# A change to a kernel

A Trainium2 kernel in Tile for eight cores. Each change is traced through the code before it is run; then its result is given, and at the end why.

## The inputs

From the reference program:

~~~python
kernel_name = 'mk_macaron_d1_jaxref_r4_f77b80'
~~~

The reference program's inputs, by name, type and shape, before any split over the cores:

~~~text
L0_attn_x: bfloat16 [2, 4096, 256]
L0_attn_Wq: bfloat16 [256, 256]
L0_attn_bq: bfloat16 [256]
L0_attn_Wk: bfloat16 [256, 256]
L0_attn_bk: bfloat16 [256]
L0_attn_Wv: bfloat16 [256, 256]
L0_attn_bv: bfloat16 [256]
L0_attn_Wo: bfloat16 [256, 256]
L0_attn_bo: bfloat16 [256]
L0_ffn_mix_kernel: bfloat16 [3, 256]
L0_ffn_W1: bfloat16 [9, 256, 64]
L0_ffn_b1: bfloat16 [9, 64]
L0_ffn_W2: bfloat16 [9, 64, 256]
L0_ffn_b2: bfloat16 [9, 256]
L0_ffn_Wo1: bfloat16 [256, 64]
L0_ffn_bo1: bfloat16 [64]
L0_ffn_Wo2: bfloat16 [64, 9]
L0_ffn_bo2: bfloat16 [9]
L0_ffn_gamma: bfloat16 [256]
L0_ffn_beta: bfloat16 [256]
~~~

## The kernel

This version passes the check below.

~~~python
import concourse.bass as bass
from concourse import mybir
from concourse.libnrt import PhysicalAddress, get_dma_mask_from_physical, logical_to_physical_core_id
BF = mybir.dt.bfloat16
F32 = mybir.dt.float32
F16 = mybir.dt.float16
I32 = mybir.dt.int32
ACT = mybir.ActivationFunctionType
OP = mybir.AluOpType
AX = mybir.AxisListType
EPS = 1e-5
LCOL = 256 + 257
def input_shard_spec():
    return {}
def _peer(arm, dst_rank):
    lg = arm.logical
    return logical_to_physical_core_id(lg - lg % 8 + dst_rank, 0, trn_type="TRN2")
def _masks(arm, ranks, n=4):
    taken = 0
    res = []
    for rk in ranks:
        pd = _peer(arm, rk)
        free = get_dma_mask_from_physical(arm.pa.phys, pd) & ~taken
        m = [e for e in range(16) if free >> e & 1][:n]
        assert len(m) == n, (rk, m)
        mask = sum(1 << e for e in m)
        taken |= mask
        res.append((mask, PhysicalAddress.from_phys(pd)))
    return res
def kernel(tc, ins, outs):
    nc = tc.nc
    with tc.sbuf_pool(name="cst", bufs=1) as cst, \
            tc.sbuf_pool(name="wk", bufs=4) as wk, \
            tc.sbuf_pool(name="pp", bufs=4) as ppool, \
            tc.psum_pool(name="ps", bufs=1) as psw:
        _body(tc, nc, ins, outs[0], cst, wk, ppool, psw)
class _Op:
    def __init__(self, eng, dur, alloc=(), free=(), need=(), sets=()):
        self.ways = list(zip(eng, dur)) if isinstance(eng, tuple) else [(eng, dur)]
        self.alloc, self.free, self.need, self.sets = alloc, free, need, sets
def _schedule(gens, caps, events, start):
    free = {e: start for e in ("PE", "DVE", "ACT", "Pool")}
    rel = {t: [0.0] * n for t, n in caps.items()}
    live = []
    for prio, t0, gen in gens:
        live.append([prio, t0, gen, next(gen), None])
    def lag(g, e):
        return 0.0 if g[4] is None or g[4] == e == "PE" else 0.13 if g[4] == e else 0.2
    while live:
        best = None
        for g in live:
            prio, t, gen, op, _ = g
            if any(n not in events for n in op.need):
                continue
            for n in op.need:
                t = max(t, events[n])
            ok = True
            for tag in op.alloc:
                back = [v for v in rel[tag] if v is not None]
                if not back:
                    ok = False
                    break
                t = max(t, min(back) + 0.15)
            if not ok:
                continue
            _, t, e, dur = min((max(t + lag(g, e), free[e]) + d + (BIAS if e == "DVE" else 0), max(t + lag(g, e), free[e]), e, d) for e, d in op.ways)
            key = (round(t * 10), prio)
            if best is None or key < best[0]:
                best = (key, t, g, e, dur)
        assert best is not None, [(g[0], g[3].ways, [n for n in g[3].need if n not in events], g[3].alloc) for g in live]
        _, t, g, eng, dur = best
        prio, _, gen, op, _ = g
        end = t + dur
        free[eng] = end
        ids = []
        for tag in op.alloc:
            k = min((v, i) for i, v in enumerate(rel[tag]) if v is not None)[1]
            ids.append((tag, k))
            rel[tag][k] = None
        for tag, k in op.free:
            rel[tag][k] = end
        for n, d in op.sets:
            events[n] = end + d
        try:
            nxt = gen.send(ids if len(op.ways) == 1 else (eng, ids))
        except StopIteration:
            live.remove(g)
            continue
        g[1], g[3], g[4] = end, nxt, eng
    return free
def _drain(gen):
    n = 0
    try:
        op = next(gen)
        while True:
            n += 1
            ids = [(t, n % CAPS[t]) for t in op.alloc]
            op = gen.send(ids if len(op.ways) == 1 else (op.ways[0][0], ids))
    except StopIteration:
        pass
def _body(tc, nc, ins, out, cst, wk, ppool, psw):
    x = ins["L0_attn_x"]
    V, S, G, T = nc.vector, nc.scalar, nc.gpsimd, nc.tensor
    D = nc.sync
    def ct(shape, dt, name):
        return cst.tile(shape, dt, name=name)
    sched = tc.manual_schedule(engines={mybir.EngineType.Pool, mybir.EngineType.DVE, mybir.EngineType.PE, mybir.EngineType.Activation, mybir.EngineType.SP})
    sched.__enter__()
    warm = ct([1, 1], F32, "warm")
    V.memset(warm[:], 0.0)
    hL = ct([128, 9, 2], F16, "hL")
    hR = ct([128, 9, 2], F16, "hR")
    V.memset(hL[:], 0.0)
    V.memset(hR[:], 0.0)
    S.activation(warm[:], warm[:], ACT.Tanh)
    pid = nc.partition_id()
    b = (pid >> 2).with_bounds(min_val=0, max_val=1)
    r = (pid & 3).with_bounds(min_val=0, max_val=3)
    xsb = ct([128, 8, 256], BF, "xsb")
    xv = x[:, :, :].rearrange("b (j r p) d -> p b j r d", r=4, p=128)
    hx = ct([16, 256], BF, "hx")
    xc = x[:, :, :].rearrange("b (c q) d -> (b c) q d", q=512)
    def load_x(lo, hi):
        D.dma_start(out=xsb[:, lo:hi, :], in_=xv[:, bass.ds(b, 1), lo:hi, bass.ds(r, 1), :])
    kmb = ct([128, 3, 2], BF, "kmb")
    w1 = ct([128, 2, 640], BF, "w1")
    wo2b = ct([65, 9], BF, "wo2b")
    bo1b = ct([64, 1], BF, "bo1b")
    w2 = ct([128, 5, 256], BF, "w2")
    b1b = ct([128, 5], BF, "b1b")
    gb = ct([128, 2, 256], BF, "gb")
    bob = ct([128, 256], BF, "bob")
    wq = ppool.tile([128, 2, 256], BF, name="wq", tag="P3", bufs=1)
    wkx = ct([128, 2, 257], BF, "wkx")
    bqb = ct([128, 2], BF, "bqb")
    wv = ppool.tile([128, 2, 256], BF, name="wv", tag="P2", bufs=1)
    wo = ppool.tile([128, 2, 256], BF, name="wo", tag="P1", bufs=1)
    bvb = ct([128, 2], BF, "bvb")
    V.memset(w2[64:128, 4, :], 0.0)
    A = nc.scalar
    W1 = ins["L0_ffn_W1"]
    W2 = ins["L0_ffn_W2"]
    B1i = ins["L0_ffn_b1"]
    bc = lambda t: t.rearrange("(o d) -> o d", o=1).broadcast_to([128, 256])
    A.dma_start(out=kmb[:], in_=ins["L0_ffn_mix_kernel"].rearrange("t (h f) -> f t h", h=2))
    load_x(0, 2)
    A.dma_start(out=w1[:, :, 512:576], in_=ins["L0_ffn_Wo1"].rearrange("(h f) m -> f h m", h=2))
    A.dma_start(out=w1[:, :, 576:640], in_=W1[8].rearrange("(h f) m -> f h m", h=2))
    for h in range(2):
        A.dma_start(out=w1[:, h, 0:512].rearrange("f (p m) -> f p m", p=8), in_=W1[0:8, h * 128:(h + 1) * 128, :].rearrange("p f m -> f p m"))
    ql = ((r * 128 + 511) & 511).with_bounds(min_val=0, max_val=511)
    qr = ((r * 128 + 128) & 511).with_bounds(min_val=0, max_val=511)
    c0 = b * 8
    cl = (c0 + ((r + 3) >> 2)).with_bounds(min_val=0, max_val=9)
    cr = (c0 + ((r + 1) >> 2)).with_bounds(min_val=0, max_val=9)
    D.dma_start(out=hx[1:8, :], in_=xc[bass.ds(cl, 7), bass.ds(ql, 1), :])
    D.dma_start(out=hx[0:1, :], in_=xc[bass.ds(c0, 1), bass.ds(ql, 1), :])
    D.dma_start(out=hx[8:15, :], in_=xc[bass.ds(cr, 7), bass.ds(qr, 1), :])
    D.dma_start(out=hx[15:16, :], in_=xc[bass.ds(c0 + 7, 1), bass.ds(qr, 1), :])
    load_x(2, 8)
    D.dma_start(out=bo1b[:], in_=ins["L0_ffn_bo1"].rearrange("(m o) -> m o", o=1))
    D.dma_start(out=wo2b[0:64, :], in_=ins["L0_ffn_Wo2"][:, :])
    D.dma_start(out=wo2b[64:65, :], in_=ins["L0_ffn_bo2"].rearrange("(o p) -> o p", o=1))
    for c in range(4):
        D.dma_start(out=w2[:, c, :], in_=W2[0:8, 16 * c:16 * c + 16, :].rearrange("p m d -> m p d"))
        D.dma_start(out=b1b[:, c:c + 1], in_=B1i[0:8, 16 * c:16 * c + 16].rearrange("p m -> m p"))
    D.dma_start(out=w2[0:64, 4, :], in_=W2[8])
    D.dma_start(out=b1b[0:64, 4:5], in_=B1i[8:9].rearrange("c m -> m c"))
    D.dma_start(out=w2[64:73, 4, :], in_=ins["L0_ffn_b2"][:, :])
    D.dma_start(out=gb[:, 0, :], in_=bc(ins["L0_ffn_gamma"]))
    D.dma_start(out=gb[:, 1, :], in_=bc(ins["L0_ffn_beta"]))
    D.dma_start(out=wo[:], in_=ins["L0_attn_Wo"].rearrange("(h k) e -> k h e", h=2))
    D.dma_start(out=wv[:], in_=ins["L0_attn_Wv"].rearrange("(h k) e -> k h e", h=2))
    D.dma_start(out=bvb[:], in_=ins["L0_attn_bv"].rearrange("(h k) -> k h", h=2))
    D.dma_start(out=bob[:], in_=bc(ins["L0_attn_bo"]))
    D.dma_start(out=wq[:], in_=ins["L0_attn_Wq"].rearrange("(h k) e -> k h e", h=2))
    D.dma_start(out=wkx[:, :, 0:256], in_=ins["L0_attn_Wk"].rearrange("(h k) e -> k h e", h=2))
    D.dma_start(out=wkx[:, :, 256:257], in_=ins["L0_attn_bk"].rearrange("(h k o) -> k h o", h=2, o=1))
    D.dma_start(out=bqb[:], in_=ins["L0_attn_bq"].rearrange("(h k) -> k h", h=2))
    onb = ct([128, 128], BF, "onb")
    V.memset(onb[:], 1.0)
    idb = ct([128, 128], BF, "idb")
    idh = ct([128, 128], F16, "idh")
    G.affine_select(out=idb[:], in_=onb[:], pattern=[[-1, 128]], compare_op=OP.is_equal, fill=0.0, base=0, channel_multiplier=1)
    mhalf = ct([128, 8], F32, "mhalf")
    V.memset(mhalf[:], -0.5)
    vt = ct([16, 4], F32, "vt")
    V.memset(vt[:], 1.0)
    G.affine_select(out=vt[:], in_=vt[:], pattern=[[100, 4]], compare_op=OP.not_equal, fill=0.0, base=0, channel_multiplier=1)
    G.affine_select(out=vt[:], in_=vt[:], pattern=[[100, 4]], compare_op=OP.not_equal, fill=0.0, base=-315, channel_multiplier=1)
    ramp = ct([128, 9], F32, "ramp")
    for p in range(9):
        V.memset(ramp[:, p:p + 1], float(2 ** (8 - p)))
    t32 = [ct([128, 128], F32, f"t32{i}") for i in range(NS)]
    hkb = [ct([128, 640], BF, f"hkb{i}") for i in range(NS)]
    for i in range(NS):
        G.memset(t32[i][64:128, :], 1.0)
        V.memset(hkb[i][:, 576:640], 0.0)
    V.tensor_copy(idh[:], idb[:])
    valid = ct([16, 1], F32, "valid")
    kmf = ct([128, 6], F32, "kmf")
    dg = ct([128, 6, 128], BF, "dg")
    wo2 = ct([128, 9], F32, "wo2")
    bo1 = ct([64, 1], F32, "bo1")
    gh = ct([128, 256], BF, "gh")
    bh = ct([128, 256], F32, "bh")
    xT = ct([128, 2, 8, 130], F16, "xT")
    xT2 = ct([128, 2, 8, 130], F16, "xT2")
    edge = [ct([128, 2, 2], F16, f"edge{g}") for g in range(8)]
    x1 = ct([128, 8, 256], F32, "x1")
    x2 = ct([128, 8, 256], F32, "x2")
    rla = ct([128, 8], F32, "rla")
    rall = ct([128, 8, 8], F32, "rall")
    stair = ppool.tile([128, 896], BF, name="stair", tag="a0", bufs=1)
    msk = ct([128, 4, 128], BF, "msk")
    eall = ct([128, 8, 32], F16, "eall")
    mine = [ct([128, LCOL], BF, f"mine{i}") for i in range(8)]
    every = [ct([128, 4, LCOL], BF, f"every{i}") for i in range(8)]
    qT = [ct([128, 2, 128], BF, f"qT{i}") for i in range(8)]
    orx = [ct([128, 8, 256], BF, f"orx{i}") for i in range(8)]
    osb = [o[:, 0, :] for o in orx]
    orx2 = [nc.dram_tensor(f"orx2_{i}", [128, 8, 256], BF) for i in range(8)]
    V.memset(wo2[:], 0.0)
    for g in range(8):
        V.memset(mine[g][:, 512:513], 1.0)
    B1 = ppool.tile([128, 640], BF, name="B1", tag="a2", bufs=1)
    G.memset(B1[:], 0.0)
    onf = ppool.tile([128, 128], F32, name="onf", tag="P4", bufs=1)
    nob = ct([128, 128], BF, "nob")
    G.memset(onf[:], 1.0)
    G.memset(nob[:], -1.0)
    V.tensor_copy(kmf[:], kmb[:].rearrange("f t h -> f (t h)"))
    for i in range(6):
        V.tensor_scalar(dg[:, i, :], idb[:], kmf[:, i:i + 1], None, op0=OP.mult)
    def consts2b():
        yield _Op("DVE", 0.15, need=("dwo2",), sets=(("wo2", 0.2),))
        V.tensor_copy(bo1[:], bo1b[:])
        V.tensor_copy(wo2[0:65, :], wo2b[:])
    def consts3():
        yield _Op("Pool", 0.9)
        G.affine_select(out=stair[:].rearrange("p (a c) -> p a c", c=128), in_=onb[:].unsqueeze(1).broadcast_to([128, 7, 128]), pattern=[[128, 7], [1, 128]], compare_op=OP.is_ge, fill=0.0, base=-384, channel_multiplier=-1)
        for kt in range(4):
            yield _Op("Pool", 0.23, sets=((("msk", kt), 0.2),))
            G.tensor_copy(msk[:, kt, :], stair[:, bass.ds((r + (3 - kt)) * 128, 128)])
    def copy(e, out, in_):
        (S.copy if e == "ACT" else V.tensor_copy if e == "DVE" else G.tensor_copy)(out, in_)
    AD = ("ACT", "DVE")
    def pt(w, shape, dt=F32, name="w"):
        return psw.tile(shape, dt, name=name, tag=f"b{w[1]}", bufs=1)
    def ln_stats(srcs, parts, name, need=(), shift=None):
        n = len(srcs)
        mv = wk.tile([128, n, 2], F32, name=name + "mv", tag="mv", bufs=16)
        sts = []
        for i, s in enumerate(srcs):
            yield _Op("DVE", 0.335, need=need)
            st = wk.tile([128, 6], F32, name=name + "st", tag="st", bufs=16)
            V.bn_stats(st[:parts], s)
            sts.append(st)
        yield _Op("DVE", 0.075 * n)
        for i in range(n):
            V.bn_aggr(mv[:parts, i, :], sts[i][:parts])
        yield _Op("DVE", 0.07)
        rs = wk.tile([128, n], F32, name=name + "rs", tag="rs", bufs=16)
        V.tensor_scalar(rs[:parts], mv[:parts, :, 1], EPS, None, op0=OP.add)
        if shift is not None:
            yield _Op("DVE", 0.07)
            nm = wk.tile([128, n], F32, name=name + "nm", tag="nmn", bufs=16)
            V.tensor_scalar(nm[:parts], mv[:parts, :, 0], -1.0, None, op0=OP.mult)
        yield _Op("Pool", 0.345 + 0.16 * n)
        G.tensor_tensor(rs[:parts], rs[:parts], mhalf[:parts, :n], op=OP.pow)
        if shift is None:
            return rs, mv
        yield _Op("Pool", 0.15)
        nb = wk.tile([128, n], F32, name=name + "nb", tag="nb", bufs=16)
        G.tensor_scalar(nb[:parts], rs[:parts], nm[:parts, 0:1], shift, op0=OP.mult, op1=OP.add)
        return rs, nb
    def halo1():
        rs, mv = yield from ln_stats([hx[:]], 16, "h", need=("dhx",))
        yield _Op("DVE", 0.7)
        xlh = wk.tile([16, 256], F16, name="xlh", tag="xlh", bufs=1)
        V.tensor_copy(valid[:], vt[:, bass.ds(r, 1)])
        V.tensor_scalar(rs[:16], rs[:16], valid[:], None, op0=OP.mult)
        V.tensor_scalar(xlh[:], hx[:], mv[:16, 0, 0:1], rs[:16, 0:1], op0=OP.subtract, op1=OP.mult)
        (w,) = yield _Op("PE", 0.05, alloc=("bank",))
        ph = pt(w, [128, 2, 16], F16, "ph")
        for h in range(2):
            T.transpose(ph[:, h, :], xlh[:, h * 128:(h + 1) * 128], idh[:16, :16])
        yield _Op("DVE", 0.17, free=(w,), sets=(("halo", 0.2),))
        V.tensor_copy(xT[:, :, :, 0], ph[:, :, 0:8])
        V.tensor_copy(xT[:, :, :, 129], ph[:, :, 8:16])
    xlns = {}
    def ffn_a(js, src, which, need=()):
        rs, mv = yield from ln_stats([src(j) for j in js], 128, f"a{which}", need=need)
        for i, j in enumerate(js):
            yield _Op("DVE", 0.256 if which == 1 else 0.323, sets=((("xln", which, j), 0.2),))
            xln = wk.tile([128, 256], F16, name="xln", tag=f"xln{min(which, 2)}", bufs=8)
            V.tensor_scalar(xln[:], src(j), mv[:, i, 0:1], rs[:, i:i + 1], op0=OP.subtract, op1=OP.mult)
            xlns[which, j] = xln
    def ffn_t(j, xTt, which):
        (w,) = yield _Op("PE", 0.14, alloc=("bank",), need=(("xln", which, j),))
        xln = xlns[which, j]
        p = pt(w, [128, 2, 128], F16, "ptr")
        for h in range(2):
            T.transpose(p[:, h, :], xln[:, h * 128:(h + 1) * 128], idh[:])
        if which >= 2:
            yield _Op("DVE", 0.075, sets=((("edge", j), 0.1),))
            V.tensor_copy(edge[j][:].rearrange("p e h -> p h e"), p[:, :, 0:128:127])
        e, _ = yield _Op(AD, (0.265, 0.2), free=(w,))
        copy(e, xTt[:, :, j, 1:129], p[:])
    def ffn_b(j, xTt, which, src, dst, need, sets):
        slot, w = yield _Op("PE", 0.4, alloc=("slot", "bank"), need=need)
        par = slot[1]
        xln = xlns[which, j]
        pm = pt(w, [128, 2, 128], F32, "pm")
        for h in range(2):
            for t in range(3):
                T.matmul(pm[:, h, :], lhsT=dg[:, t * 2 + h, :], rhs=xTt[:, h, j, t:t + 128], start=t == 0, stop=t == 2)
        e, _ = yield _Op(AD, (0.265, 0.33), free=(w,))
        xm = wk.tile([128, 2, 128], F16, name="xm", tag="xm", bufs=NS)
        copy(e, xm[:], pm[:])
        (w,) = yield _Op("PE", 0.2, alloc=("bank",))
        pz = pt(w, [128, 192], F32, "pz")
        for h in range(2):
            T.matmul(pz[:, 0:128], lhsT=w1[:, h, 512:640], rhs=xm[:, h, :], start=h == 0, stop=h == 1)
        for h in range(2):
            T.matmul(pz[:, 128:192], lhsT=xm[:, h, :], rhs=w1[:, h, 576:640], start=h == 0, stop=h == 1)
        yield _Op("ACT", 0.36, need=("wo2",), free=(w,))
        S.activation(t32[par][0:64, :], pz[0:64, 0:128], ACT.Tanh, bias=bo1[:])
        hs = wk.tile([128, 576], BF, name="hs", tag="hs", bufs=NS)
        S.copy(hs[:, 512:576], pz[:, 128:192])
        (wh,) = yield _Op("PE", 0.5, alloc=("bank",))
        hp = pt(wh, [128, 512], F32, "hp")
        for h in range(2):
            T.matmul(hp[:], lhsT=xm[:, h, :], rhs=w1[:, h, 0:512], start=h == 0, stop=h == 1)
        (w,) = yield _Op("PE", 0.1, alloc=("bank",))
        sc = pt(w, [128, 16], F32, "sc")[:, 0:9]
        T.matmul(sc, lhsT=t32[par][:], rhs=wo2[:], start=True, stop=True)
        mx = wk.tile([128, 2], F32, name="mx", tag="mx", bufs=NS)
        eq = wk.tile([128, 9], F32, name="eq", tag="eq", bufs=NS)
        e, _ = yield _Op(AD, (0.48, 0.6), free=(wh,))
        copy(e, hs[:, 0:512].rearrange("t (m p) -> t p m", p=8), hp[:].rearrange("t (p m) -> t p m", p=8))
        yield _Op("DVE", 0.075)
        V.tensor_reduce(mx[:, 0:1], sc, axis=AX.X, op=OP.max)
        yield _Op("DVE", 0.14, free=(w,))
        V.scalar_tensor_tensor(eq[:], sc, mx[:, 0:1], ramp[:], op0=OP.is_equal, op1=OP.mult, accum_out=mx[:, 1:2])
        yield _Op("DVE", 0.135)
        hk = hkb[par]
        V.tensor_scalar(hk[:, 576:585], eq[:], 2.0, mx[:, 1:2], op0=OP.mult, op1=OP.is_gt)
        yield _Op("DVE", 0.335)
        V.tensor_tensor(hk[:, 0:512].rearrange("t (m p) -> t m p", p=8), hs[:, 0:512].rearrange("t (m p) -> t m p", p=8),
                        hk[:, 576:584].unsqueeze(1).broadcast_to([128, 64, 8]), op=OP.mult)
        yield _Op("DVE", 0.13)
        V.tensor_tensor(hk[:, 512:576], hs[:, 512:576], hk[:, 584:585].broadcast_to([128, 64]), op=OP.mult)
        (w,) = yield _Op("PE", 0.32, alloc=("bank",))
        pk = pt(w, [128, 5, 128], BF, "pk")
        for c in range(5):
            T.transpose(pk[:, c, :], hk[:, c * 128:(c + 1) * 128], idb[:])
        e, _ = yield _Op(AD, (0.585, 0.4), free=(w,))
        hm = wk.tile([128, 5, 128], BF, name="hm", tag="hm", bufs=NS)
        copy(e, hm[:], pk[:])
        yield _Op("Pool", 0.63, need=("gb",))
        xb = wk.tile([128, 256], F32, name="xb", tag="xb", bufs=5)
        G.tensor_tensor(xb[:], src, bh[:], op=OP.add)
        (w,) = yield _Op("PE", 0.75, alloc=("bank",), need=("w2",))
        pc = pt(w, [128, 256], F32, "pc")
        T.matmul(pc[:], lhsT=idh[:], rhs=xln[:], start=True, stop=False)
        for c in range(5):
            T.matmul(pc[:], lhsT=hm[:, c, :], rhs=w2[:, c, :], start=False, stop=c == 4)
        yield _Op("ACT", 0.36)
        sq = wk.tile([128, 256], BF, name="sq", tag="sq", bufs=2)
        rs = wk.tile([128, 1], F32, name="rsb", tag="rs", bufs=16)
        S.activation(sq[:], pc[:], ACT.Square, accum_out=rs[:])
        yield _Op("DVE", 0.34, free=(w,))
        t2 = wk.tile([128, 256], F32, name="t2", tag="t2", bufs=4)
        V.tensor_tensor(t2[:], pc[:], gh[:], op=OP.mult)
        yield _Op("Pool", 0.15)
        G.tensor_scalar(rs[:], rs[:], 1.0 / 256, EPS, op0=OP.mult, op1=OP.add)
        yield _Op("Pool", 0.505)
        G.tensor_tensor(rs[:], rs[:], mhalf[:, 0:1], op=OP.pow)
        yield _Op("DVE", 0.4, free=(slot,), sets=sets)
        V.scalar_tensor_tensor(dst, t2[:], rs[:, 0:1], xb[:], op0=OP.mult, op1=OP.add)
    Aw = ct([128, 2, 256], BF, "Aw")
    wvo = ct([128, 2, 256], BF, "wvo")
    cq = ct([128, 2], F32, "cq")
    cst_row = ct([128, 256], F32, "crow")
    def fold0():
        rsum = ct([128, 5], F32, "rsum")
        junk = wk.tile([128, 256], BF, name="sq", tag="sq", bufs=2)
        for c in range(5):
            yield _Op("ACT", 0.4, need=("db",))
            S.activation(junk[:], w2[:, c, :], ACT.Identity, accum_out=rsum[:, c:c + 1])
        yield _Op("DVE", 0.07)
        V.tensor_scalar(rsum[:], rsum[:], -1.0 / 256, None, op0=OP.mult)
        for c in range(5):
            e, _ = yield _Op(("DVE", "Pool"), (0.21, 0.45))
            if e == "DVE":
                V.tensor_scalar(w2[:, c, :], w2[:, c, :], rsum[:, c:c + 1], None, op0=OP.add)
            else:
                G.tensor_scalar(w2[:, c, :], w2[:, c, :], 1.0, rsum[:, c:c + 1], op0=OP.mult, op1=OP.add)
        yield _Op("DVE", 0.6)
        mask8 = ct([128, 8], BF, "mask8")
        V.tensor_reduce(mask8[:], idb[:].rearrange("r (a k) -> r k a", k=8), axis=AX.X, op=OP.max)
        V.tensor_tensor(B1[:, 0:512].rearrange("r (c k) -> r c k", k=128)[:, :, 64:72], mask8[:].unsqueeze(1).broadcast_to([128, 4, 8]), b1b[:, 0:4].unsqueeze(2).broadcast_to([128, 4, 8]), op=OP.mult)
        V.tensor_copy(B1[0:64, 584:585], b1b[0:64, 4:5])
        (w,) = yield _Op("PE", 0.9, alloc=("bank",))
        pb = pt(w, [128, 256], F32, "pb")
        for c in range(5):
            T.matmul(pb[:], lhsT=B1[:, c * 128:(c + 1) * 128], rhs=w2[:, c, :], start=c == 0, stop=c == 4)
        yield _Op("DVE", 0.34, free=(w,), sets=(("w2", 0.2),))
        V.tensor_tensor(w2[64:73, 4, :], pb[64:73, :], w2[64:73, 4, :], op=OP.add)
    def fold0b():
        yield _Op("Pool", 1.0, need=("dgb",), sets=(("gb", 0.2),))
        G.tensor_scalar(bh[:], gb[:, 1, :], 0.5, 0.0, op0=OP.mult, op1=OP.add)
        G.tensor_scalar(gh[:], gb[:, 0, :], 0.5, 0.0, op0=OP.mult, op1=OP.add)
    woT = ppool.tile([128, 2, 256], BF, name="woT", tag="P0", bufs=1)
    def fold1():
        (w,) = yield _Op("PE", 0.3, alloc=("bank",), need=("dwv",))
        pw = pt(w, [128, 2, 2, 128], BF, "pw")
        for v in range(2):
            for d in range(2):
                T.transpose(pw[:, v, d, :], wo[:, d, v * 128:(v + 1) * 128], idb[:])
        yield _Op("ACT", 0.48, free=(w,))
        S.copy(woT[:], pw[:].rearrange("p v d c -> p v (d c)"))
        (w,) = yield _Op("PE", 0.6, alloc=("bank",))
        pv = pt(w, [128, 2, 256], F32, "pv")
        for e in range(2):
            for v in range(2):
                T.matmul(pv[:, e, :], lhsT=wv[:, v, e * 128:(e + 1) * 128], rhs=woT[:, v, :], start=v == 0, stop=v == 1)
        yield _Op("ACT", 0.48, free=(w,), sets=(("wvo", 0.2),))
        S.copy(wvo[:], pv[:])
        (w,) = yield _Op("PE", 0.6, alloc=("bank",), need=("dbo",))
        pr = pt(w, [128, 256], F32, "pr")
        for v in range(2):
            T.matmul(pr[:], lhsT=bvb[:, v:v + 1].broadcast_to([128, 128]), rhs=woT[:, v, :], start=v == 0, stop=False)
        for e in range(2):
            T.matmul(pr[:], lhsT=nob[:], rhs=wvo[:, e, :], start=False, stop=e == 1)
        yield _Op("ACT", 0.27, free=(w,))
        S.copy(cst_row[:], pr[:])
        yield _Op("Pool", 0.65, sets=(("crow", 0.2),))
        G.tensor_tensor(cst_row[:], cst_row[:], bob[:], op=OP.add)
    def fold2():
        sA = ct([128, 2], F32, "sA")
        rk = ct([128, 2], F32, "rk")
        gk = ct([128, 2], F32, "gk")
        pas = ppool.tile([128, 2, 257], F32, name="pas", tag="a3", bufs=1)
        rks = ppool.tile([128, 256], F32, name="rks", tag="a1", bufs=1)
        for k in range(2):
            yield _Op("ACT", 0.4, need=("dwq",))
            S.activation(rks[:], wkx[:, k, 0:256], ACT.Identity, accum_out=rk[:, k:k + 1])
        for e in range(2):
            (w,) = yield _Op("PE", 0.3, alloc=("bank",))
            pa = pt(w, [128, 257], F32, "pa")
            for k in range(2):
                T.matmul(pa[:], lhsT=wq[:, k, e * 128:(e + 1) * 128], rhs=wkx[:, k, :], start=k == 0, stop=k == 1)
            yield _Op("ACT", 0.45, free=(w,))
            S.activation(pas[:, e, 0:256], pa[:, 0:256], ACT.Identity, accum_out=sA[:, e:e + 1])
            S.copy(pas[:, e, 256:257], pa[:, 256:257])
        yield _Op("Pool", 0.15)
        G.tensor_tensor(sA[:], pas[:, :, 256], sA[:], op=OP.subtract)
        yield _Op("Pool", 0.15)
        G.tensor_scalar(sA[:], sA[:], 1.0 / 256, 0.0, op0=OP.mult, op1=OP.add)
        yield _Op("Pool", 0.15)
        G.tensor_tensor(rk[:], wkx[:, :, 256], rk[:], op=OP.subtract)
        for e in range(2):
            yield _Op("Pool", 0.45)
            G.tensor_scalar(Aw[:, e, :], pas[:, e, 0:256], sA[:, e:e + 1], 1.0 / 16, op0=OP.add, op1=OP.mult)
        yield _Op("Pool", 0.15)
        G.tensor_tensor(gk[:], rk[:], bqb[:], op=OP.mult)
        (w,) = yield _Op("PE", 0.6, alloc=("bank",))
        pq = pt(w, [128, 8], F32, "pq")
        for k in range(2):
            T.matmul(pq[:, 0:1], lhsT=onf[:], rhs=gk[:, k:k + 1], start=k == 0, stop=k == 1)
        for d in range(2):
            for k in range(2):
                T.matmul(pq[:, 1 + d:2 + d], lhsT=wkx[:, k, d * 128:(d + 1) * 128], rhs=bqb[:, k:k + 1], start=k == 0, stop=k == 1)
            for k in range(2):
                T.matmul(pq[:, 3 + d:4 + d], lhsT=Aw[:, k, d * 128:(d + 1) * 128], rhs=onb[:, 0:1], start=k == 0, stop=k == 1)
        g0 = ct([128, 1], F32, "g0")
        yield _Op("DVE", 0.07)
        V.tensor_scalar(g0[:], pq[:, 0:1], 1.0 / 256, None, op0=OP.mult)
        yield _Op("DVE", 0.13)
        V.tensor_scalar(cq[:], pq[:, 1:3], g0[:], 1.0 / 16, op0=OP.add, op1=OP.mult)
        yield _Op("DVE", 0.07, free=(w,), sets=(("cq", 0.2),))
        V.tensor_tensor(cq[:], cq[:], pq[:, 3:5], op=OP.subtract)
    def kslice(kt, h):
        return every[kt // 4][:, kt % 4, h * 128:(h + 1) * 128]
    def vslice(kt):
        return every[kt // 4][:, kt % 4, 256:513]
    ov = out[:, :, :].rearrange("b (j r p) d -> b p r j d", r=4, p=128)
    with tc.collective(replica_groups=[list(range(8))],
                       shared_outs=[hL[:], hR[:], rall[:], eall[:]] + [e[:] for e in every] + [o[:] for o in orx + orx2], sems=28) as cc:
        kvsem, edsem, osem = cc.sems[0:8], cc.sems[8:16], cc.sems[16:24]
        fsem, e2sem, o2sem, lsem = cc.sems[24:28]
        def proj(j):
            rs, nb = yield from ln_stats([x1[:, j, :]], 128, "p", shift=1.0)
            e, _ = yield _Op(("Pool", "DVE"), (0.53, 0.33))
            y = wk.tile([128, 256], BF, name="y", tag="y", bufs=4)
            (G if e == "Pool" else V).tensor_scalar(y[:], x1[:, j, :], rs[:, 0:1], nb[:, 0:1], op0=OP.mult, op1=OP.add)
            (w,) = yield _Op("PE", 0.14, alloc=("bank",))
            p = pt(w, [128, 2, 128], BF, "pty")
            for h in range(2):
                T.transpose(p[:, h, :], y[:, h * 128:(h + 1) * 128], idb[:])
            m = mine[j]
            yT = m[:, 0:256].rearrange("p (h t) -> p h t", h=2)
            e, _ = yield _Op(AD, (0.265, 0.2), free=(w,))
            copy(e, m[:, 0:256], p[:].rearrange("p h t -> p (h t)"))
            (w,) = yield _Op("PE", 0.26, alloc=("bank",), need=("wvo",))
            pv = pt(w, [128, 256], F32, "pvv")
            for e in range(2):
                T.matmul(pv[:], lhsT=yT[:, e, :], rhs=wvo[:, e, :], start=e == 0, stop=e == 1)
            e, _ = yield _Op(AD, (0.265, 0.33), free=(w,))
            copy(e, m[:, 256:512], pv[:])
            yield _Op("Pool", 0.5, sets=((("kv", j), 3.5), (("proj", j), 0.0)))
            for arm in tc.SwitchCoreId([mybir.EngineType.Pool], n=128):
                rank = arm.logical % 8
                base = rank - rank % 4
                tr = []
                for mask, pa in _masks(arm, [base + i for i in range(4)]):
                    tr.append(bass.RemoteDMATransfer(dma_engine_mask=mask, srcs=[m[:]], dsts=[bass.Dst(every[j][:, rank % 4, :], rid=pa.rid, pnc=pa.pnc, write_sem=kvsem[j].sem)], alu_op=bass.HOSTGEN_ALU_COPY))
                cc.remote_dma_fused(tr, local_sem=lsem)
            (w,) = yield _Op("PE", 0.26, alloc=("bank",), need=("cq",))
            pq = pt(w, [128, 2, 128], F32, "pqq")
            for d in range(2):
                for e in range(2):
                    T.matmul(pq[:, d, :], lhsT=Aw[:, e, d * 128:(d + 1) * 128], rhs=yT[:, e, :], start=e == 0, stop=e == 1)
            e, _ = yield _Op(AD, (0.5, 0.335), free=(w,), sets=((("q", j), 0.2),))
            if e == "DVE":
                V.tensor_tensor(qT[j][:], pq[:], cq[:].unsqueeze(2).broadcast_to([128, 2, 128]), op=OP.add)
            else:
                for d in range(2):
                    S.activation(qT[j][:, d, :], pq[:, d, :], ACT.Identity, bias=cq[:, d:d + 1])
            yield _Op("Pool", 0.68, need=("crow",), sets=((("x1c", j), 0.2),))
            G.tensor_tensor(x1[:, j, :], x1[:, j, :], cst_row[:], op=OP.add)
        Os = {}
        units = []
        for j in range(8):
            order = list(range(j + 1)) if j < 4 else [j] + list(range(j))
            units += [(j, u, i == 0, i == j) for i, u in enumerate(order)]
        def unit(k):
            j, u, first, last = units[k]
            need = (("q", j), ("kv", j)) + ((("S", k - 1),) if k else ())
            (w,) = yield _Op("PE", 0.53, alloc=("bank",), need=need, sets=((("S", k), 0.0),))
            if first:
                cc.wait_inc(kvsem[j], 16, acquire=[every[j][:]], expected_ns=4000)
            s = pt(w, [128, 512], F32, "s")
            for n in range(4):
                for h in range(2):
                    T.matmul(s[:, n * 128:(n + 1) * 128], lhsT=kslice(4 * u + n, h), rhs=qT[j][:, h, :], start=h == 0, stop=h == 1)
            e, _ = yield _Op(AD, (0.48, 0.6))
            if e == "ACT":
                S.activation(s[:], s[:], ACT.Abs)
            else:
                V.tensor_scalar(s[:].bitcast(I32), s[:].bitcast(I32), 0x7FFFFFFF, None, op0=OP.bitwise_and)
            (ip,) = yield _Op("ACT", 0.48, alloc=("P",), free=(w,))
            P = ppool.tile([128, 512], BF, name="P", tag=f"P{ip[1]}", bufs=1)
            S.activation(P[:], s[:], ACT.Exp)
            if u == j:
                e, _ = yield _Op(("DVE", "Pool"), (0.335, 1.11), need=(("msk", 3),))
                (V if e == "DVE" else G).tensor_tensor(P[:], P[:], msk[:].rearrange("p k q -> p (k q)"), op=OP.mult)
            res = yield _Op("PE", 0.53, alloc=("bank",) if first else (), free=(ip,), need=(("AV", k - 1),) if k else (), sets=((("AV", k), 0.0),))
            if first:
                Os[j] = (pt(res[0], [128, 257], F32, "O"), res[0])
            O, io = Os[j]
            for n in range(4):
                T.matmul(O[:], lhsT=P[:, n * 128:(n + 1) * 128], rhs=vslice(4 * u + n), start=first and n == 0, stop=last and n == 3)
            if last:
                yield from attn_end(j, O, io)
        def attn_end(j, O, io):
            yield _Op("DVE", 0.07, need=(("x1c", j),))
            V.reciprocal(rla[:, j:j + 1], O[:, 256:257])
            yield _Op("DVE", 0.4, free=(io,))
            V.scalar_tensor_tensor(x2[:, j, :], O[:, 0:256], rla[:, j:j + 1], x1[:, j, :], op0=OP.mult, op1=OP.add)
            yield from ffn_a([j], lambda j: x2[:, j, :], 2)
            yield from ffn_t(j, xT2, 2)
            yield _Op("Pool", 0.5, need=(("edge", j),), sets=((("ed", j), 2.8),))
            for arm in tc.SwitchCoreId([mybir.EngineType.Pool], n=128):
                rank = arm.logical % 8
                base, rr = rank - rank % 4, rank % 4
                (mr, par_), (ml, pal) = _masks(arm, [base + (rr + 1) % 4, base + (rr + 3) % 4])
                lo = j + (1 if rr == 3 else 0)
                ro = j + (0 if rr == 0 else 1)
                cc.remote_dma_fused([
                    bass.RemoteDMATransfer(dma_engine_mask=mr, srcs=[edge[j][:, 1]], dsts=[bass.Dst(hL[:, lo, :], rid=par_.rid, pnc=par_.pnc, write_sem=edsem[j].sem)], alu_op=bass.HOSTGEN_ALU_COPY),
                    bass.RemoteDMATransfer(dma_engine_mask=ml, srcs=[edge[j][:, 0]], dsts=[bass.Dst(hR[:, ro, :], rid=pal.rid, pnc=pal.pnc, write_sem=edsem[j].sem)], alu_op=bass.HOSTGEN_ALU_COPY)], local_sem=lsem)
            if j == 7:
                yield _Op("Pool", 0.1)
                cc.remote_dma_broadcast_einops(rall[:], rla[:], remote_sem=fsem, repeat="R p f -> S p R f")
        def ffn1a(js, need):
            yield from ffn_a(js, lambda j: xsb[:, j, :], 1, need)
        def ffn1(j):
            yield from ffn_t(j, xT, 1)
            yield from ffn_b(j, xT, 1, xsb[:, j, :], x1[:, j, :], ("halo",), ())
            yield from proj(j)
        def store(j, rx):
            for bb in range(2):
                D.dma_start(out=ov[bb, :, :, j, :], in_=rx[:, 4 * bb:4 * bb + 4, :])
        waited = set()
        def ffn2(j):
            yield _Op("DVE", 0.15, need=(("ed", j), ("ed", min(j + 1, 7))), sets=((("h2", j), 0.2),))
            for k in (j, j + 1):
                if k < 8 and k not in waited:
                    waited.add(k)
                    cc.wait_inc(edsem[k], 8, acquire=[hL[:, k:k + 2], hR[:, k:k + 2]], expected_ns=3000)
            V.tensor_copy(xT2[:, :, j, 0], hL[:, j, :])
            V.tensor_copy(xT2[:, :, j, 129], hR[:, j + 1, :])
            yield from ffn_b(j, xT2, 2, x2[:, j, :], osb[j], (("h2", j),), ())
            yield _Op("Pool", 0.5, sets=((("out", j), 0.0),))
            for arm in tc.SwitchCoreId([mybir.EngineType.Pool], n=128):
                rank = arm.logical % 8
                if rank == 0:
                    continue
                ((mask, pa),) = _masks(arm, [0], NO)
                cc.remote_dma_fused([bass.RemoteDMATransfer(dma_engine_mask=mask, srcs=[osb[j]], dsts=[bass.Dst(orx[j][:, rank, :], rid=pa.rid, pnc=pa.pnc, write_sem=osem[j].sem)], alu_op=bass.HOSTGEN_ALU_COPY)], local_sem=lsem)
        ev = {"dx0": 4.3, "dhx": 6.2, "dx2": 8.0, "dwo2": 8.5, "db": 11.0, "dgb": 12.5, "dwv": 13.5, "dbo": 14.5, "dwq": 16.0}
        gens = [(0, 0, ffn1a([0, 1], ("dx0",))), (1, 0, halo1()), (2, 0, consts2b()), (3, 0, ffn1a([2, 3], ("dx2",))),
                (35, 9.0, ffn1a([4, 5], ("dx2",))), (55, 14.0, ffn1a([6, 7], ("dx2",))),
                (4, 0, fold0()), (4, 0, fold0b()), (5, 0, fold1()), (6, 0, fold2()), (60, 18.0, consts3())]
        gens += [(10 * (j + 1), 0, ffn1(j)) for j in range(8)]
        gens += [(200 + k, 0, unit(k)) for k in range(36)]
        gens += [(400 + j, 0, ffn2(j)) for j in range(8)]
        fin = _schedule(gens, CAPS, ev, 4.0)
        print("planned", fin)
        sched.__exit__(None, None, None)
        for arm in tc.SwitchCoreId([mybir.EngineType.Pool, mybir.EngineType.SP], n=128):
            if arm.logical % 8:
                cc.wait_inc(lsem, 8 * (16 + 8 + NO), acquire_for_writing=[t[:] for t in mine + edge] + osb, block_collective=True)
                continue
            for j in range(8):
                cc.wait_inc(osem[j], 7 * NO, acquire=[orx[j][:]])
                store(j, orx[j])
            cc.wait_inc(lsem, 8 * (16 + 8), acquire_for_writing=[t[:] for t in mine + edge], block_collective=True)
        cc.wait_inc(fsem, 16, acquire=[rall[:]])
        ok = ct([128, 64], F32, "ok")
        okm = ct([128, 1], BF, "okm")
        V.tensor_scalar(ok[:], rall[:].rearrange("p r j -> p (r j)"), 1e-30, None, op0=OP.is_gt)
        V.tensor_reduce(okm[:], ok[:], axis=AX.X, op=OP.min)
        pf = pt((0, 0), [1, 1], F32, "pf")
        T.matmul(pf[:], lhsT=okm[:], rhs=onb[:, 0:1], start=True, stop=True)
        fl = ct([1, 1], I32, "fl")
        V.tensor_copy(fl[:], pf[:])
        fv = nc.values_load(fl[0:1, 0:1], min_val=0, max_val=128)
        with tc.If(fv < THRESH):
            slow(tc, nc, V, S, G, T, ct, psw, pt, wk, ppool, kslice, vslice, qT, msk, idb, x1, x2)
            for j in range(8):
                _drain(ffn_a([j], lambda j: x2[:, j, :], 3))
                _drain(ffn_t(j, xT2, 3))
            ed2 = ct([128, 2, 8, 2], F16, "ed2")
            V.tensor_copy(ed2[:, 0].rearrange("p s h -> p h s"), xT2[:, :, :, 1])
            V.tensor_copy(ed2[:, 1].rearrange("p s h -> p h s"), xT2[:, :, :, 128])
            cc.remote_dma_broadcast_einops(eall[:], ed2[:].rearrange("p e s h -> p (e s h)"), remote_sem=e2sem, repeat="R p f -> S p R f")
            cc.wait_inc(e2sem, 16, acquire=[eall[:]])
            ev = eall[:].rearrange("p r (e s h) -> p r e s h", e=2, s=8)
            for e, off in ((1, 3), (0, 1)):
                pd = ct([128, 10, 2], F16, f"pad{e}")
                V.memset(pd[:], 0.0)
                nb = (b * 4 + ((r + off) & 3)).with_bounds(min_val=0, max_val=7)
                V.tensor_copy(pd[:, 1:9, :], ev[:, bass.ds(nb, 1), e, :, :].rearrange("p r s h -> p (r s) h"))
                st = ((r + 3) >> 2).with_bounds(min_val=0, max_val=1) if e else (1 + ((r + 1) >> 2)).with_bounds(min_val=1, max_val=2)
                V.tensor_copy(xT2[:, :, :, 0 if e else 129], pd[:, bass.ds(st, 8), :].rearrange("p s h -> p h s"))
            for j in range(8):
                _drain(ffn_b(j, xT2, 3, x2[:, j, :], osb[j], (), ()))
                cc.remote_dma_broadcast_einops(orx2[j][:], osb[j], remote_sem=o2sem, repeat="R p f -> S p R f")
            cc.wait_inc(o2sem, 128, acquire=[o[:] for o in orx2])
            for j in range(8):
                store(j, orx2[j])
THRESH = 128
BIAS = 0.3
NO = 8
NS = 8
CAPS = {"bank": 8, "a": 4, "P": 5, "slot": NS}
def slow(tc, nc, V, S, G, T, ct, psw, pt, wk, ppool, kslice, vslice, qT, msk, idb, x1, x2):
    mq = ct([128, 4, 128], BF, "mq")
    p = pt((0, 0), [128, 4, 128], BF, "pmq")
    for kt in range(4):
        T.transpose(p[:, kt, :], msk[:, kt, :], idb[:])
    V.tensor_copy(mq[:], p[:])
    def scores(j, u):
        s = pt((0, 1 + u % 3), [128, 512], F32, "s")
        for n in range(4):
            for h in range(2):
                T.matmul(s[:, n * 128:(n + 1) * 128], lhsT=qT[j][:, h, :], rhs=kslice(4 * u + n, h), start=h == 0, stop=h == 1)
        a = ppool.tile([128, 512], F32, name="a", tag=f"a{u % 2}", bufs=1)
        V.tensor_scalar(a[:].bitcast(I32), s[:].bitcast(I32), 0x7FFFFFFF, None, op0=OP.bitwise_and)
        if u == j:
            V.tensor_tensor(a[:], a[:], mq[:].rearrange("p k q -> p (k q)"), op=OP.mult)
        return a
    for j in range(8):
        nm = wk.tile([128, 9], F32, name="nm", tag="nm")
        for u in range(j + 1):
            a = scores(j, u)
            V.tensor_reduce(nm[:, u:u + 1], a[:], axis=AX.X, op=OP.max)
        V.tensor_reduce(nm[:, 8:9], nm[:, 0:j + 1], axis=AX.X, op=OP.max)
        V.tensor_scalar(nm[:, 8:9], nm[:, 8:9], -1.0, None, op0=OP.mult)
        O = pt((0, 6), [128, 257], F32, "O")
        for u in range(j + 1):
            a = scores(j, u)
            P = ppool.tile([128, 512], BF, name="P", tag=f"P{u % 2}", bufs=1)
            S.activation(P[:], a[:], ACT.Exp, bias=nm[:, 8:9])
            if u == j:
                V.tensor_tensor(P[:], P[:], mq[:].rearrange("p k q -> p (k q)"), op=OP.mult)
            pp = pt((0, 4 + u % 2), [128, 4, 128], BF, "pp")
            for n in range(4):
                T.transpose(pp[:, n, :], P[:, n * 128:(n + 1) * 128], idb[:])
            PT = ppool.tile([128, 4, 128], BF, name="PT", tag="PT", bufs=2)
            V.tensor_copy(PT[:], pp[:])
            for n in range(4):
                T.matmul(O[:], lhsT=PT[:, n, :], rhs=vslice(4 * u + n), start=u == 0 and n == 0, stop=u == j and n == 3)
        rl = wk.tile([128, 1], F32, name="rl", tag="rl")
        V.reciprocal(rl[:], O[:, 256:257])
        V.scalar_tensor_tensor(x2[:, j, :], O[:, 0:256], rl[:], x1[:, j, :], op0=OP.mult, op1=OP.add)
~~~

## The check

Each version is built for the chip and then run in the instruction-level simulator with its race detector on. The run must end, and the outputs must be finite and agree with the reference within bounds. A version can fail by a data race, a semaphore race, a deadlock, NaN or inf, wrong values, a read of memory that it has not written, or a refusal by the build. The simulator fills memory that was never written with NaN and refuses most reads of bytes that still belong to an earlier tile. Tile gives a tile its slot at its first write; tiles of one tag take their slots in the order in which the code first writes them, while other ready work may be reordered; a deadlock over slots is found when the kernel is built.

## Change 1, to the kernel above

~~~diff
--- before.py
+++ after.py
@@ -47,7 +47,7 @@
     def lag(g, e):
         return 0.0 if g[4] is None or g[4] == e == "PE" else 0.13 if g[4] == e else 0.2
     while live:
-        best = None
+        cand = []
         for g in live:
             prio, t, gen, op, _ = g
             if any(n not in events for n in op.need):
@@ -64,11 +64,10 @@
             if not ok:
                 continue
             _, t, e, dur = min((max(t + lag(g, e), free[e]) + d + (BIAS if e == "DVE" else 0), max(t + lag(g, e), free[e]), e, d) for e, d in op.ways)
-            key = (round(t * 10), prio)
-            if best is None or key < best[0]:
-                best = (key, t, g, e, dur)
-        assert best is not None, [(g[0], g[3].ways, [n for n in g[3].need if n not in events], g[3].alloc) for g in live]
-        _, t, g, eng, dur = best
+            cand.append((t, prio, len(cand), g, e, dur))
+        assert cand, [(g[0], g[3].ways, [n for n in g[3].need if n not in events], g[3].alloc) for g in live]
+        t0, _, _, _, eng, _ = min(cand)
+        _, _, t, g, dur = min((c[1], c[2], c[0], c[3], c[5]) for c in cand if c[4] == eng and c[0] <= t0 + WAIT)
         prio, _, gen, op, _ = g
         end = t + dur
         free[eng] = end
@@ -308,26 +307,43 @@
         e, _ = yield _Op(AD, (0.265, 0.2), free=(w,))
         copy(e, xTt[:, :, j, 1:129], p[:])
     def ffn_b(j, xTt, which, src, dst, need, sets):
-        slot, w = yield _Op("PE", 0.4, alloc=("slot", "bank"), need=need)
+        xln = xlns[which, j]
+        xm = wk.tile([128, 2, 128], F16, name="xm", tag="xm", bufs=NS)
+        if which == 2 and j in ONPOOL:
+            kf = kmf[:].rearrange("f (t h) -> f t h", h=2)
+            cv = [wk.tile([128, 2, 128], F32, name="cv", tag=f"cv{t}", bufs=1) for t in range(3)]
+            for t in range(3):
+                yield _Op("Pool", 0.6, need=need)
+                G.tensor_tensor(cv[t][:], xTt[:, :, j, t:t + 128], kf[:, t].unsqueeze(2).broadcast_to([128, 2, 128]), op=OP.mult)
+            yield _Op("Pool", 0.68)
+            G.tensor_tensor(cv[0][:], cv[0][:], cv[1][:], op=OP.add)
+            (slot,) = yield _Op("Pool", 0.68, alloc=("slot",))
+            G.tensor_tensor(xm[:], cv[0][:], cv[2][:], op=OP.add)
+        else:
+            slot, w = yield _Op("PE", 0.4, alloc=("slot", "bank"), need=need)
+            pm = pt(w, [128, 2, 128], F32, "pm")
+            for h in range(2):
+                for t in range(3):
+                    T.matmul(pm[:, h, :], lhsT=dg[:, t * 2 + h, :], rhs=xTt[:, h, j, t:t + 128], start=t == 0, stop=t == 2)
+            e, _ = yield _Op(AD, (0.265, 0.33), free=(w,))
+            copy(e, xm[:], pm[:])
         par = slot[1]
-        xln = xlns[which, j]
-        pm = pt(w, [128, 2, 128], F32, "pm")
-        for h in range(2):
-            for t in range(3):
-                T.matmul(pm[:, h, :], lhsT=dg[:, t * 2 + h, :], rhs=xTt[:, h, j, t:t + 128], start=t == 0, stop=t == 2)
-        e, _ = yield _Op(AD, (0.265, 0.33), free=(w,))
-        xm = wk.tile([128, 2, 128], F16, name="xm", tag="xm", bufs=NS)
-        copy(e, xm[:], pm[:])
         (w,) = yield _Op("PE", 0.2, alloc=("bank",))
         pz = pt(w, [128, 192], F32, "pz")
         for h in range(2):
             T.matmul(pz[:, 0:128], lhsT=w1[:, h, 512:640], rhs=xm[:, h, :], start=h == 0, stop=h == 1)
         for h in range(2):
             T.matmul(pz[:, 128:192], lhsT=xm[:, h, :], rhs=w1[:, h, 576:640], start=h == 0, stop=h == 1)
-        yield _Op("ACT", 0.36, need=("wo2",), free=(w,))
+        direct = which in DIRECT
+        if direct:
+            yield _Op("ACT", 0.25, need=("wo2",))
+        else:
+            yield _Op("ACT", 0.36, need=("wo2",), free=(w,))
+        wz = w
         S.activation(t32[par][0:64, :], pz[0:64, 0:128], ACT.Tanh, bias=bo1[:])
-        hs = wk.tile([128, 576], BF, name="hs", tag="hs", bufs=NS)
-        S.copy(hs[:, 512:576], pz[:, 128:192])
+        if not direct:
+            hs = wk.tile([128, 576], BF, name="hs", tag="hs", bufs=NS)
+            S.copy(hs[:, 512:576], pz[:, 128:192])
         (wh,) = yield _Op("PE", 0.5, alloc=("bank",))
         hp = pt(wh, [128, 512], F32, "hp")
         for h in range(2):
@@ -337,8 +353,9 @@
         T.matmul(sc, lhsT=t32[par][:], rhs=wo2[:], start=True, stop=True)
         mx = wk.tile([128, 2], F32, name="mx", tag="mx", bufs=NS)
         eq = wk.tile([128, 9], F32, name="eq", tag="eq", bufs=NS)
-        e, _ = yield _Op(AD, (0.48, 0.6), free=(wh,))
-        copy(e, hs[:, 0:512].rearrange("t (m p) -> t p m", p=8), hp[:].rearrange("t (p m) -> t p m", p=8))
+        if not direct:
+            e, _ = yield _Op(AD, (0.48, 0.6), free=(wh,))
+            copy(e, hs[:, 0:512].rearrange("t (m p) -> t p m", p=8), hp[:].rearrange("t (p m) -> t p m", p=8))
         yield _Op("DVE", 0.075)
         V.tensor_reduce(mx[:, 0:1], sc, axis=AX.X, op=OP.max)
         yield _Op("DVE", 0.14, free=(w,))
@@ -346,11 +363,11 @@
         yield _Op("DVE", 0.135)
         hk = hkb[par]
         V.tensor_scalar(hk[:, 576:585], eq[:], 2.0, mx[:, 1:2], op0=OP.mult, op1=OP.is_gt)
-        yield _Op("DVE", 0.335)
-        V.tensor_tensor(hk[:, 0:512].rearrange("t (m p) -> t m p", p=8), hs[:, 0:512].rearrange("t (m p) -> t m p", p=8),
+        yield _Op("DVE", 0.6 if direct else 0.335, free=(wh,) if direct else ())
+        V.tensor_tensor(hk[:, 0:512].rearrange("t (m p) -> t m p", p=8), hp[:].rearrange("t (p m) -> t m p", p=8) if direct else hs[:, 0:512].rearrange("t (m p) -> t m p", p=8),
                         hk[:, 576:584].unsqueeze(1).broadcast_to([128, 64, 8]), op=OP.mult)
-        yield _Op("DVE", 0.13)
-        V.tensor_tensor(hk[:, 512:576], hs[:, 512:576], hk[:, 584:585].broadcast_to([128, 64]), op=OP.mult)
+        yield _Op("DVE", 0.13, free=(wz,) if direct else ())
+        V.tensor_tensor(hk[:, 512:576], pz[:, 128:192] if direct else hs[:, 512:576], hk[:, 584:585].broadcast_to([128, 64]), op=OP.mult)
         (w,) = yield _Op("PE", 0.32, alloc=("bank",))
         pk = pt(w, [128, 5, 128], BF, "pk")
         for c in range(5):
@@ -529,13 +546,14 @@
             else:
                 for d in range(2):
                     S.activation(qT[j][:, d, :], pq[:, d, :], ACT.Identity, bias=cq[:, d:d + 1])
-            yield _Op("Pool", 0.68, need=("crow",), sets=((("x1c", j), 0.2),))
-            G.tensor_tensor(x1[:, j, :], x1[:, j, :], cst_row[:], op=OP.add)
         Os = {}
         units = []
         for j in range(8):
             order = list(range(j + 1)) if j < 4 else [j] + list(range(j))
             units += [(j, u, i == 0, i == j) for i, u in enumerate(order)]
+        def addrow(j):
+            yield _Op("Pool", 0.68, need=("crow", ("q", j)), sets=((("x1c", j), 0.2),))
+            G.tensor_tensor(x1[:, j, :], x1[:, j, :], cst_row[:], op=OP.add)
         def unit(k):
             j, u, first, last = units[k]
             need = (("q", j), ("kv", j)) + ((("S", k - 1),) if k else ())
@@ -616,6 +634,7 @@
                 (35, 9.0, ffn1a([4, 5], ("dx2",))), (55, 14.0, ffn1a([6, 7], ("dx2",))),
                 (4, 0, fold0()), (4, 0, fold0b()), (5, 0, fold1()), (6, 0, fold2()), (60, 18.0, consts3())]
         gens += [(10 * (j + 1), 0, ffn1(j)) for j in range(8)]
+        gens += [(150 + j, 0, addrow(j)) for j in range(8)]
         gens += [(200 + k, 0, unit(k)) for k in range(36)]
         gens += [(400 + j, 0, ffn2(j)) for j in range(8)]
         fin = _schedule(gens, CAPS, ev, 4.0)
@@ -665,6 +684,9 @@
                 store(j, orx2[j])
 THRESH = 128
 BIAS = 0.3
+WAIT = 0.0
+DIRECT = ()
+ONPOOL = (0, 1, 2, 3, 4)
 NO = 8
 NS = 8
 CAPS = {"bank": 8, "a": 4, "P": 5, "slot": NS}
~~~

### Trace

1. The diff, hunk by hunk.
 - `_schedule`: `best` becomes a list `cand`; the engine of `min(cand)` is taken, then the lowest `prio` on that engine with `c[0] <= t0 + WAIT`. The `round(t * 10)` bucket goes. This touches every issue order and bank number.
 - `ffn_b` head: `xln` and `xm` move up. For `which == 2 and j in ONPOOL`, three Pool multiplies into `cv0`, `cv1`, `cv2` (F32, `bufs=1`) and two Pool adds give `xm`. Otherwise the old matmul path runs.
 - `ffn_b` middle, three hunks: `direct = which in DIRECT` chooses between `hs` and reading `pz`/`hp`.
 - `proj`/`addrow`: the `cst_row` addition to `x1[:, j, :]` moves to its own generator.
 - `gens` gains eight `addrow` entries at priority `150 + j`.
 - Constants: `WAIT = 0.0`, `DIRECT = ()`, `ONPOOL = (0, 1, 2, 3, 4)`.

2. Selection code. Can `min` compare generators or lists and raise? The first tuple is `(t, prio, len(cand), g, ...)`; the third field is unique, so comparison stops there. The second is `(c[1], c[2], ...)`; the index is unique again. `t0` belongs to the winner, so the filtered set is never empty. Unpacking gives `t`, `g`, `dur`, with `eng` from the first `min`. Sound Python.

3. Can the new order make the planner run out of banks? `bank` has 8 slots, `P` has 5. A first `AV` needs an `O` bank while later `S` operations also take banks. When `attn_end(j)` frees `io`, a waiting first `AV` and a later `S` both get `t = min(back) + 0.15` before the lag; with both ready earlier and PE busy past both starts, the tie goes to the smaller `200 + k`, so `AV` wins. If the masked `P` were late, or PE free sooner, `S` could take that bank. The exact plan cannot be computed by hand, so a small risk stays.

4. `DIRECT` is empty, so `direct` is False everywhere. `free=(w,)` stays on the 0.36 ACT operation, `hs` is allocated and written as before, `hp` is freed at the copy, and the two DVE operations have `free=()`. `wz` goes unused. No change in behaviour.

5. Moved `xln = xlns[which, j]`: does the key exist? In `ffn1`, `ffn_b` is entered after `ffn_t`, which needed `("xln", 1, j)`. Its first operation can be chosen only after `ffn_a` was sent the operation that sets the event, and that send runs on through `xlns[which, j] = xln`. In `ffn2`, entry follows `("ed", j)`, later still. For `which == 3` the earlier `_drain(ffn_a(...))` has filled it.

6. `xm` is created before its `slot` is held. The slot is given at the first write, and both paths write it only after `slot` is held. At most 8 slots are live against `bufs=NS` = 8. The name stands in both branches.

7. Operands of the Pool path. `xTt[:, :, j, t:t + 128]` is [128, 2, 128] F16, columns t to t+127 of 130. `kmf` is [128, 6] in order (t h), so `kf[:, t]` is [128, 2], the same scalar as `dg[:, t * 2 + h, :]`. The broadcast gives [128, 2, 128]. All are in SBUF; the Trainium skill's PSUM page forbids PSUM operands for GpSimd, and there are none. The mixed F16/F32 multiply resembles `G.tensor_tensor(xb[:], src, bh[:], op=OP.add)`, where `src` can be bf16. The F32 sum rounded into F16 `xm` equals the matmul result up to rounding.

8. Ordering on Pool. The GPSIMD page of the Trainium skill says consecutive Pool instructions are no barrier between cores. Here every operand covers the same partitions in and out, and Tile draws the dependencies. Columns 0 and 129 of `xT2` are written by DVE under the `h2` operation before these reads in emission order, so Tile orders them too.

9. Space. `cv` adds 3 × 2 × 128 × 4 = 3072 bytes. Large items: `every` 32832, `orx` 32768, `mine` 8208, `x1` and `x2` 16384, `xT` and `xT2` 8320, `hkb` 10240, `hs` 9216, `hm` 10240, `xln` tags 8192, and the rest near 70 KB. The sum is around 207,000 bytes against about 212,992 usable. The margin is over 5 KiB.

10. `cv0` to `cv2` have one buffer each, and the planner has no resource for them: `yield _Op("Pool", 0.6, need=need)` allocates nothing. Can `ffn2(1)` emit its first multiply before `ffn2(0)` emits its last add? If so, Pool would wait for a release by a later instruction of its own queue, a deadlock. The lag makes it easy: within one generator the next Pool operation starts at end + 0.13, while another generator that is ready starts at end. So everything rests on whether two of these are ready together.

11. Numbers for that. Uncontended, one convolution lasts 3 × 0.6 + 2 × 0.68 + 4 × 0.13 = 3.68. `ffn2(0)` is gated by `ed` 1, `ffn2(1)` by `ed` 2. Between lie the three units of j = 2, each with 0.53 + 0.53 on PE, so at least about 3.2, and more because PE also carries `ffn_b` and `proj` (roughly 3 per block). For the next pairs the floor is four units (4.2), five (5.3) and six (6.4), plus the PE work of `ffn2`.

12. Pool contention works the other way. In the `ffn1` phase each j puts roughly 3.5 on Pool (`pow`, `y`, send, `xb`, `addrow`), so five chained operations of `ffn2(0)` can be stretched. Spacing of `ed` stretches over the same period, as `attn_end` also needs Pool for its `pow` and its send, and `addrow` for `x1c`. The pair 0/1 is narrow; the pairs 2/3 and 3/4 are comfortable. The printed lines alone do not settle the overlap.

13. `addrow(j)`: needs `crow` and `("q", j)`. The last `x1[:, j, :]` readers in `proj` (statistics and `y`) are emitted before `q`. `attn_end` requires `("x1c", j)`, so its read follows in emission. The slow path reads `x1` later. This closes.

14. Semaphores: sends, `wait_inc` counts and `lsem` totals are untouched, and the final `8 * (16 + 8 + NO)` still fits.

15. Weighing. Operands, values, space and semaphores hold. The riskiest access is the single-buffered `cv0` across adjacent `ffn2(j)`; an overlap would show as a slot deadlock at the build. What keeps it apart is the gate `need=(("ed", j), ("ed", min(j + 1, 7)))`, which spaces the blocks by j + 2 units. That is enough for later pairs and probable for the first. The forecast leans to a pass, with deadlock as the main alternative.

Verdict before the run: it passes the check (chance of passing: 57 in 100).

### Result

The version deadlocked.

~~~text
concourse.bass_interp.DeadlockException: Deadlock detected!
Tile cv_2937 (needed by I-3107, InstTensorTensor from kernel.py::317) is waiting for a slot of tag 'cv0' of pool 'wk' (bufs=1); all of that tag's slots are held by cv_2910.
If the tiles on a line above must be live at the same time, raise bufs= for their tag or give some of them another tag.
Core 0, ins I-3118, InstTensorTensor from kernel.py::319 deadlocked waiting for instruction I-3107, InstTensorTensor from kernel.py::317 to start in instruction I-3118
Core 0, ins I-3132, InstTensorTensor from kernel.py::317 deadlocked waiting for instruction I-3118, InstTensorTensor from kernel.py::319 to start in instruction I-3132
Core 0, ins I-3141, InstTensorTensor from kernel.py::269 deadlocked waiting for instruction I-3132, InstTensorTensor from kernel.py::317 to start in instruction I-3141
Core 0, ins I-3152, InstRemoteWaitInc from kernel.py::621 deadlocked waiting for instruction I-3141, InstTensorTensor from kernel.py::269 to start in instruction I-3152
Core 0, ins I-3154, InstTensorCopy from kernel.py::623 deadlocked waiting for instruction I-3152, InstRemoteWaitInc from kernel.py::621 to complete in instruction I-3154
Core 0, ins I-3159, InstTensorTensor from kernel.py::321 deadlocked waiting for instruction I-3118, InstTensorTensor from kernel.py::319 to complete in instruction I-3159
Core 0, ins I-3159, InstTensorTensor from kernel.py::321 deadlocked waiting for instruction I-3152, InstRemoteWaitInc from kernel.py::621 to start in instruction I-3159
Core 0, ins I-3167, InstTensorScalarPtr from kernel.py::296 deadlocked waiting for instruction I-3141, InstTensorTensor from kernel.py::269 to complete in instruction I-3167
Core 0, ins I-3167, InstTensorScalarPtr from kernel.py::296 deadlocked waiting for instruction I-3154, InstTensorCopy from kernel.py::623 to start in instruction I-3167
Core 0, ins I-3169, InstRemoteWaitInc from concourse/kern
~~~

## Trying a fix

Step 10 found this fault: `cv_2937`, needed by I-3107 at line 317, waits for the one `cv0` slot held by `cv_2910`, whose last reader is likely I-3159 at line 321, behind I-3107 on Pool. The planner must own `cv` from the first multiply to the last add; that needs no space.

~~~diff
--- before.py
+++ after.py
@@ -313,10 +313,11 @@
             kf = kmf[:].rearrange("f (t h) -> f t h", h=2)
             cv = [wk.tile([128, 2, 128], F32, name="cv", tag=f"cv{t}", bufs=1) for t in range(3)]
+            held = []
             for t in range(3):
-                yield _Op("Pool", 0.6, need=need)
+                held += yield _Op("Pool", 0.6, alloc=() if t else ("cv",), need=need)
                 G.tensor_tensor(cv[t][:], xTt[:, :, j, t:t + 128], kf[:, t].unsqueeze(2).broadcast_to([128, 2, 128]), op=OP.mult)
             yield _Op("Pool", 0.68)
             G.tensor_tensor(cv[0][:], cv[0][:], cv[1][:], op=OP.add)
-            (slot,) = yield _Op("Pool", 0.68, alloc=("slot",))
+            (slot,) = yield _Op("Pool", 0.68, alloc=("slot",), free=held)
             G.tensor_tensor(xm[:], cv[0][:], cv[2][:], op=OP.add)
         else:
@@ -690,5 +691,5 @@
 NO = 8
 NS = 8
-CAPS = {"bank": 8, "a": 4, "P": 5, "slot": NS}
+CAPS = {"bank": 8, "a": 4, "P": 5, "slot": NS, "cv": 1}
 def slow(tc, nc, V, S, G, T, ct, psw, pt, wk, ppool, kslice, vslice, qT, msk, idb, x1, x2):
     mq = ct([128, 4, 128], BF, "mq")
~~~

A second block can emit its first multiply only after the last add of the block before it, so each `cv` tile is released by earlier Pool instructions. A block that waits for `cv` holds no slot or bank, so the new resource closes no cycle, and space is unchanged. The plan shifts, which may expose tiles the planner does not count, such as `xb` with 5 buffers or `t2` with 4, or a bank shortage. A pass is more likely. Chance of passing: 72 in 100.

The patched version passed the check.

The run confirms that counting `cv` in the planner removes the slot deadlock; the patched version was not run on a chip. With one buffer per tag this order is needed, so the patch cures the fault. It rules out any overlap of two Pool convolutions, which the one `cv0` buffer did not allow in any case, and keeps every part of the change. The planner still counts neither `xb` (5 buffers) nor `t2` (4); no run showed a failure there.

## Why change 1 failed

The rule that decides the case comes from the account of Tile under The check and from the manual order: an instruction that needs a slot must not stand, on an in-order queue, ahead of the reader whose completion frees that slot. Before the change these lines had no `cv` tiles. `xm` was first written only under a `slot`, which the planner caps at `NS`, the same number as its buffers.

On a chip. The build stops while the instructions are being ordered, so no program exists and nothing reaches a chip.

The trace in hindsight. Step 10 found the mechanism exactly; steps 11, 12 and 15 talked it away. Step 15 said `need=(("ed", j), ("ed", min(j + 1, 7)))` keeps the blocks apart. That gate only sets an earliest time: it bounds when `ffn2(j)` may start, never when the previous block has finished its five Pool operations. Step 11 compared an uncontended 3.68 with a spacing floor, though its own uncontended figure is a minimum and step 12 lists other Pool work that stretches it. The spacing of 3.2 was no floor either: a score operation waits only for `q`, `kv`, `("S", k - 1)` and a bank, so the scores of j = 2 may run before the last `AV` of j = 1, and only three `AV` operations, about 1.6 on PE, must lie between.

The printed code showed more. Selection now takes the lowest `prio` among equal earliest starts, and `ffn2` has `prio` `400 + j`, the largest numbers and so last in every tie. Nothing in `alloc` or `free` closed the overlap, whereas `slot`, `bank` and `P` tiles all have planner entries. Step 12's "comfortable" for the pairs 2/3 and 3/4 was likewise unproved. The patched version keeps every other line of the change, so none of those lines by itself makes this check fail.

To carry over. When a change adds tiles with few buffers to code emitted by a hand-written planner in manual order, check for each tag that the planner counts it, or that a counted resource or a dependency already puts the last use of the old tile ahead of the first write of the new one; an earliest-start gate between blocks is no substitute.
